# A change to a kernel

A Trainium2 kernel in raw Bass. Each change is traced through the code before it is run; then its result is given, and at the end why.

## The inputs

From the reference program:

~~~python
kernel_name = 'mk_perceiver_d1_seqx_r4_b5f8c8'
~~~

The reference program's inputs, by name, type and shape:

~~~text
x: float32 [64, 32, 256]
ctx_768: float32 [64, 257, 192]
L0_xattn_Wq: float32 [256, 256]
L0_xattn_bq: float32 [256]
L0_xattn_Wk: float32 [192, 256]
L0_xattn_bk: float32 [256]
L0_xattn_Wv: float32 [192, 256]
L0_xattn_bv: float32 [256]
L0_xattn_Wo: float32 [256, 256]
L0_xattn_bo: float32 [256]
L0_attn_W: float32 [256, 256]
L0_attn_proj: float32 [256]
L0_attn_concat_w: float32 [256, 512]
L0_attn_concat_b: float32 [256]
L0_ffn_Wg: float32 [8, 256]
L0_ffn_W1: float32 [8, 1024, 256]
L0_ffn_b1: float32 [8, 1024]
L0_ffn_Wo: float32 [256, 512]
L0_ffn_bo: float32 [256]
~~~

## The kernel

This version passes the check below. Parts that the changes do not touch are left out, as marked.

~~~python
from contextlib import ExitStack
import numpy as np
import concourse.bass as bass
from concourse import mybir
ALU = mybir.AluOpType
ACT = mybir.ActivationFunctionType
AX = mybir.AxisListType
F32 = mybir.dt.float32
F32R = mybir.dt.float32r
F16 = mybir.dt.float16
# ... lines 11 to 17 stand in the diff
EPS = 1e-5
NEG = float(np.finfo(np.float32).min)
E, HF = 8, 512
NPAIR = T // 2
# ... lines 22 to 38 left out
def constants():
    p = np.arange(128)
    c = np.zeros((128, C_END), np.float32)
    c[:, C_ID:C_ID + 128] = np.eye(128)
    c[:, C_GM:C_GM + 2] = (p[:, None] // 16) % 2 == np.arange(2)
    c[:, C_OM:C_OM + 4] = p[:, None] // 32 == np.arange(4)
    c[:, C_R:C_R + 32] = p[:, None] % 32 == np.arange(32)
    c[:, C_MN:C_MN + 64] = np.where(np.arange(64) < (p % 64)[:, None], 0.0, NEG)
    c[:, C_M01] = (p % 64) >= 2
    c[:, C_M01 + 1] = (p % 64) < 2
    c[:, C_IOTA:C_IOTA + 8] = np.arange(8)
    c[:, C_U:C_U + 128] = p[:, None] < np.arange(128)
    c[:, C_I128:C_I128 + 128] = np.arange(128)
    c[:, C_ONE:C_ONE + 128] = 1.0
    c[:, C_PE] = np.where(p % 32 < 8, p % 32, -1)
    c[:, C_TH:C_TH + 16] = 128.0 * np.arange(16)
    c[:, C_TOK:C_TOK + 16] = 128 * np.arange(16) + p[:, None]
# ... lines 56 to 70 stand in the diff
        def sem(name):
            return ctx.enter_context(nc.semaphore(name))
        S4 = ctx.enter_context(nc.psum_tensor("scores", [128, 4, 512], F32))
        B = [S4[:, i, :] for i in range(4)]
        B += [ctx.enter_context(nc.psum_tensor(f"bank{i}", [128, 512], F32)) for i in range(4, 8)]
# ... lines 76 to 78 left out
        def put(name, shape, dt=F32):
            size = 2 if dt == F16 else 4
            for n in shape[1:]:
                size *= n
            size = -(-size // 32) * 32
            at, end = top[0]
            assert at + size <= end, (name, at + size - end)
            top[0][0] += size
            return nc.alloc_sbuf_tensor_at(name, shape, dt, offset=at)
# ... lines 88 to 90 left out
        bcol = put("bcol", [128, 8])
# ... lines 92 to 108 left out
        OT = put("OT", [128, 2, NT])
# ... lines 110 to 119 left out
        s_w3 = sem("s_w3")
# ... lines 121 to 138 left out
        s_vxe = sem("s_vxe")
        s_vd = sem("s_vd")
        s_vt = [sem(f"s_vt{i}") for i in range(4)]
        s_v1 = sem("s_v1")
        s_base = sem("s_base")
        s_basee = sem("s_basee")
        s_xbb = sem("s_xbb")
        s_ws = sem("s_ws")
# ... lines 147 to 153 stand in the diff
        s_s = sem("s_s")
        s_cl = sem("s_cl")
        s_nm = sem("s_nm")
        s_ex = sem("s_ex")
        s_t = sem("s_t")
# ... lines 159 to 165 stand in the diff
        s_br = sem("s_br")
        w_d = [sem("w_d0"), sem("w_d1")]
        w_h = sem("w_h")
        w_l = sem("w_l")
        w_s = [sem("w_s0"), sem("w_s1")]
# ... lines 171 to 178 left out
        c256 = put("c256", [128, 2, T])
        PT = put("PT", [128, 2, 2, 4, 128])
# ... lines 181 to 211 stand in the diff
            if 0 <= i < 48 and i % 16 == 6:
                uses += [(("t", i // 16 + 1, k), s_t0e, 2 * (i // 16 + 1) + k + 1) for k in range(2)]
            if 0 <= i < 48 and i % 16 == 7:
                uses += [(("q", i // 16 + 1, m), s_qe, 2 * (i // 16 + 1) + m + 1) for m in range(2)]
        spot = {u[0]: n for n, u in enumerate(uses)}
        def held(*key):
            return B[4 + spot[key] % 3]
# ... lines 219 to 222 left out
        with nc.Block() as block:
            @block.sync
            def _(sp):
# ... lines 226 to 232 left out
                sp.dma_start(bcol[:, :], d["bcol"]).then_inc(s_c, 16)
# ... lines 234 to 238 left out
                def load_ctx(j):
                    if j >= 2:
                        sp.wait_ge(s_lo, 2 * (j - 1))
                    s = s_cx[j % 2]
                    src = d["ctxT"]
                    sp.dma_start(cx[:, j % 2, 0, :, :], src[2 * j:2 * j + 2, 0:128, :].rearrange("b p n -> p b n")).then_inc(s, 16)
                    for h in range(2):
                        sp.dma_start(cx[64 * h:64 * h + 64, j % 2, 1, :, :],
                                     src[2 * j:2 * j + 2, 128:192, :].rearrange("b p n -> p b n")).then_inc(s, 16)
                load_ctx(0)
                sp.dma_start(c256[:, 0, :], d["c256"][0:128, :]).then_inc(s_w3, 16)
# ... lines 250 to 284 stand in the diff
                        load_x((7, 15).index(j) + 2)
                    if j == 3:
# ... lines 287 to 297 left out
                        sp.dma_start(xb[64:128, :, :], xbd[1]).then_inc(s_xb, 16)
            @block.gpsimd
# ... lines 300 to 307 stand in the diff
                    if c == 0:
                        g.wait_ge(s_ep, 2)
                    g.tensor_tensor(rs[:, k], mv[:, k, 1], epw[:, 0, k], ALU.add).then_inc(s_ep, 1)
# ... lines 311 to 313 left out
                def wlow(n, h):
                    g.wait_ge(s_wsh, n + 1)
                    hi, lo = whalves(n)
                    c = slice(256 * h, 256 * h + 256)
                    g.tensor_tensor(lo[:, c], wA[:, n % 2, c], hi[:, c].bitcast(F32), ALU.subtract).then_inc(s_wsd, 1)
                    g.wait_ge(s_wsd, 2 * n + h + 1)
                rstd(0)
                def split(j, n):
# ... lines 322 to 327 left out
                    if n < 2:
                        g.tensor_scalar(hA[:, b, n, :, :], cx[:, b, n, :, :], 1.0, 1.0, ALU.mult, ALU.mult
                                        ).then_inc(s_hi, 1)
                    elif n == 2:
                        g.wait_ge(s_hi, 2 * j + 2)
                        g.tensor_tensor(lA[:, b, :, :], cx[:, b, 0, :, :], hA[:, b, 0, :, :].bitcast(F32), ALU.subtract
                                        ).then_inc(s_lo, 1)
                    else:
                        g.wait_ge(s_lo, 2 * j + 1)
                        g.tensor_tensor(hA[64:128, b, 1, :, :], cx[64:128, b, 1, :, :],
                                        hA[64:128, b, 1, :, :].bitcast(F32), ALU.subtract).then_inc(s_lo, 1)
                        g.wait_ge(s_lo, 2 * j + 2)
                def spread(i):
                    if i % 16 == 0:
                        g.wait_ge(s_qe, 2 * (i // 16) + 2)
                    if i >= 2:
                        g.wait_ge(s_s, 2 * (i - 1))
                    g.tensor_tensor(QF[:, i % 2, :, :].rearrange("p m (h q) -> p m h q", h=2),
                                    qT[:, :, NQ * i:NQ * i + NQ].unsqueeze(2).broadcast_to([128, 2, 2, NQ]),
                                    gm.unsqueeze(1).unsqueeze(3).broadcast_to([128, 2, 2, NQ]), ALU.mult
                                    ).then_inc(s_qb, 1)
# ... lines 349 to 368 stand in the diff
                for n in (2, 3):
                    split(1, n)
                for i in range(T + 2):
                    if i + 1 < T:
# ... lines 373 to 393 stand in the diff
                        m = (10, 12, 14, 16, 30, 32).index(i)
                        wlow(m // 2, m % 2)
# ... lines 396 to 398 left out
                    if 47 <= i < 47 + NTILE:
                        m = i - 47
                        g.tensor_tensor(xb[:, m, :], xb[:, m, :], base[:, :], ALU.add).then_inc(s_xbb, 1)
                        g.wait_ge(s_xbb, m + 1)
            @block.vector
            def _(v):
# ... lines 405 to 411 left out
                def xnorm(c):
                    v.wait_ge(s_mv, 4 * c + 4)
                    v.wait_ge(s_rs, c + 1)
                    for n in range(4 * c, 4 * c + 4):
                        v.tensor_scalar(xa[:, n, :], xa[:, n, :], mv[:, n, 0:1], rs[:, n:n + 1],
                                        ALU.subtract, ALU.mult).then_inc(s_xn, 1)
                def qevac(c):
                    for m in range(2):
                        v.wait_ge(s_q, 2 * c + m + 1)
                        v.tensor_scalar(qT[:, m, 512 * c:512 * c + 512], held("q", c, m)[:, :], bcol[:, m:m + 1], 0.25,
                                        ALU.add, ALU.mult).then_inc(s_qe, 1)
# ... lines 423 to 426 left out
                v.tensor_copy(wH[:, :, :], wA[:, :, :]).then_inc(s_wh, 1)
                v.wait_ge(s_wh, 1)
# ... lines 429 to 436 stand in the diff
                    v.wait_ge(s_s, 2 * i + p + 1)
                    if i >= 2:
                        v.wait_ge(s_t, 2 * (i - 2) + p + 1)
                        v.wait_ge(s_tm, i - 1)
                    v.tensor_scalar(Pm[:, i % 2, 2 * p:2 * p + 2, :], S4[:, 2 * p:2 * p + 2, 0:NK], -CLAMP, CLAMP,
                                    ALU.max, ALU.min).then_inc(s_cl, 1)
                def negmax(i, p):
                    v.wait_ge(s_cl, 2 * i + p + 1)
                    v.tensor_reduce(nm[:, i % 2, 2 * p:2 * p + 2], Pm[:, i % 2, 2 * p:2 * p + 2, :], AX.X, ALU.max,
                                    negate=True).then_inc(s_nm, 1)
                def ptevac(i):
                    v.wait_ge(s_t, 2 * i + 2)
                    if i >= 2:
# ... lines 450 to 469 stand in the diff
                    v.tensor_copy(bR[:, 0:C], bcc[:, 1, :]).then_inc(s_br, 1)
                    v.wait_ge(s_br, 1)
                    v.tensor_tensor(bt[:, :], bcc[:, 1, :], bR[:, 0:C].bitcast(F32), ALU.subtract).then_inc(s_br, 1)
                    v.wait_ge(s_br, 2)
                    v.tensor_scalar(bR[:, C:2 * C], bR[:, 0:C].bitcast(F32), ident[:, 0:1], None, ALU.mult
                                    ).then_inc(s_br, 1)
                    v.wait_ge(s_br, 3)
                    v.scalar_tensor_tensor(out=bR[:, 0:C], in0=bt[:, :], scalar=ident[:, 1:2],
# ... lines 478 to 495 stand in the diff
                            stats(c)
                        if i % 16 == 4:
# ... lines 498 to 503 left out
            def _(a):
                def qchunk(c):
                    for k in range(2):
# ... lines 507 to 509 left out
                        a.activation(xnT[:, k, :], held("t", c, k)[:, :], ACT.Copy).then_inc(s_t0e, 1)
                qchunk(0)
                for j in range(2):
# ... lines 513 to 532 stand in the diff
                    if i >= 2:
                        a.wait_ge(s_o, i - 1)
                    a.activation(PT[:, i % 2, 0, :, :].rearrange("p a b -> p (a b)"), held("p", i, 0)[:, :], ACT.Copy
# ... lines 536 to 551 stand in the diff
                    if i + 1 < T:
                        vevac(i + 1)
# ... lines 554 to 565 stand in the diff
                        a.activation(whalves(n)[0], wA[:, n % 2, :], ACT.Copy).then_inc(s_wsh, 1)
            @block.tensor
            def _(t):
                t.wait_ge(s_c, 48)
                def take(*key):
                    n = spot[key]
                    if n >= 3:
                        _, s, val = uses[n - 3]
                        t.wait_ge(s, val)
                    return B[4 + n % 3]
# ... lines 576 to 596 left out
                def kproj(i, m):
                    b = take("k", i, m)
                    t.wait_ge(s_lo, 2 * (i // 2 + 1))
                    for e, (c, w) in enumerate(terms((i // 2) % 2, i % 2)):
                        mm = t.matmul(b[:, 0:NKP], w[:, 128 * m:128 * m + 128], c, start=(e == 0), stop=(e == 4))
                    mm.then_inc(s_k, 1)
                def vproj(i):
# ... lines 604 to 606 left out
                            mm = t.matmul(b[:, C * c:C * c + C], x[:, 128 * c:128 * c + 128], w[:, C:2 * C],
                                          start=(e == 0), stop=(e == 4))
# ... lines 609 to 615 stand in the diff
                        r = slice(32 * g, 32 * g + 32)
                        for m in range(2):
                            mm = t.matmul(B[g][64 * m:64 * m + 64, 0:NKP], QF[r, i % 2, m, :], kT[r, i % 2, m, :],
                                          start=True, stop=True, skip_group_check=True)
                        if g % 2:
                            mm.then_inc(s_s, 1)
                def transp(i, p):
                    b = take("p", i, p)
                    t.wait_ge(s_ex, 4 * i + 2 * p + 2)
                    for gg in range(2):
                        for c in range(2):
                            o = 256 * gg + 128 * c
# ... lines 628 to 659 stand in the diff
                t.wait_ge(s_w, 16 * 6)
                t.wait_ge(s_w3, 16 * 5)
                for k in range(2):
                    K = 128 - 64 * k
                    mm = t.matmul(B[0][0:T, 0:C], c256[0:K, k, :], wA[0:K, k, C:2 * C], start=(k == 0), stop=(k == 1))
                mm.then_inc(s_vx, 1)
                for k in range(2):
                    mm = t.matmul(B[1][:, 0:C], bcol[:, 4 + k:5 + k].broadcast_to([128, 128]), Wo[:, k, :],
# ... lines 668 to 676 stand in the diff
                    if i + 1 < T:
                        for p in range(2):
                            kproj(i + 1, p)
# ... lines 680 to 688 stand in the diff
                            transp(i - 1, p)
# ... lines 690 to 754 left out
        uses = [(("y", 0, h), u_x, h + 1) for h in range(2)]
        for k in range(6):
            c = k - 1
            if 0 <= c < 4:
                uses += [(("h", c, m), u_he, 2 * c + m + 1) for m in range(2)]
            if k < 4:
                uses += [(("t", k, h), u_tl, 2 * k + h + 1) for h in range(2)]
            if 0 <= c < 4:
                uses += [(("s", c), u_l, c + 1)]
            if k + 1 < 4:
                uses += [(("y", k + 1, h), u_x, 2 * (k + 1) + h + 1) for h in range(2)]
            if 0 <= c < 4:
                uses += [(("Y", c, h), u_ye, 2 * c + h + 1) for h in range(2)]
                uses += [(("ay", c, h), u_z, 2 * c + h + 1) for h in range(2)]
                uses += [(("at", c), u_ate, c + 1)]
            c = k - 2
            if 0 <= c < 4:
                uses += [(("t3", c, h), f_hi, 2 * c + h + 1) for h in range(2)]
                uses += [(("g", c), f_gl, c + 1)]
        place = {u[0]: n for n, u in enumerate(uses)}
        def bank(*key):
            return B[place[key] % 8]
        with nc.Block() as block:
            @block.sync
# ... lines 779 to 792 stand in the diff
                load_expert(5)
# ... lines 794 to 801 left out
            def _(t):
                t.wait_ge(s_ote, T)
# ... lines 804 to 806 left out
                def take(*key):
                    n = place[key]
                    if n >= 8:
                        _, s, val = uses[n - 8]
# ... lines 811 to 918 left out
            def _(v):
# ... lines 920 to 926 left out
                def first(c):
                    for h in range(2):
                        v.wait_ge(u_y, 2 * c + h + 1)
                        j = 4 * c + 2 * h
                        v.tensor_tensor(xb[:, j:j + 2, :], bank("y", c, h)[:, :].rearrange("p (a c) -> p a c", a=2),
                                        xb[:, j:j + 2, :], ALU.add).then_inc(u_x, 1)
# ... lines 933 to 938 left out
                def lowered(c):
                    if c >= 2:
                        v.wait_ge(u_o, 2 * (c - 1))
                    for h in range(2):
                        v.wait_ge(u_te, 2 * c + h + 1)
                        v.tensor_tensor(xTl[:, c % 2, h, :], bank("t", c, h)[:, :], xTh[:, c % 2, h, :].bitcast(F32),
                                        ALU.subtract).then_inc(u_tl, 1)
                def kept(c):
                    v.wait_ge(u_xn, 4 * c + 4)
                    v.scalar_tensor_tensor(out=xb[:, 4 * c:4 * c + 4, :], in0=xn[:, :, :], scalar=m10,
                                           in1=xb[:, 4 * c:4 * c + 4, :], op0=ALU.mult, op1=ALU.add).then_inc(u_b2, 1)
# ... lines 950 to 958 left out
                def weighted(c):
# ... lines 960 to 964 left out
                    for h in range(2):
                        r = slice(64 * h, 64 * h + 64)
                        v.tensor_tensor(Ab[r, :, 64 * h:64 * h + 64], L[r, :, :],
                                        sm[r, 2, :].unsqueeze(2).broadcast_to([64, 4, 64]), ALU.mult).then_inc(u_a, 1)
                def third(c):
                    v.wait_ge(u_b2, c + 1)
                    for h in range(2):
                        v.wait_ge(u_z, 2 * c + h + 1)
                        j = 4 * c + 2 * h
                        v.scalar_tensor_tensor(out=xb[:, j:j + 2, :],
                                               in0=zs[:, h, :].rearrange("p (a c) -> p a c", a=2), scalar=m01,
                                               in1=xb[:, j:j + 2, :], op0=ALU.mult, op1=ALU.add).then_inc(u_x3, 1)
# ... lines 977 to 982 left out
                def gate(c):
# ... lines 984 to 989 left out
                    v.tensor_tensor(gl[:, k, :], gl[:, k, :], bc(gs[:, 0, k]), ALU.subtract).then_inc(f_gs, 1)
                def choose(c):
# ... lines 992 to 1007 left out
                    for j in range(4 * c, 4 * c + 4):
                        v.tensor_tensor(cum[:, j + 1, :], cum[:, j, :], Mk[:, j, :], ALU.add).then_inc(u_cum, 1)
# ... lines 1010 to 1015 left out
                v.wait_ge(s_ote, T)
# ... lines 1017 to 1038 left out
            def _(g):
                g.wait_ge(s_ote, T)
                g.memset(Ab[:, :, :], 0.0).then_inc(u_az, 1)
                def scales(n, c, moments, step, done):
                    k = slice(4 * c, 4 * c + 4)
                    g.wait_ge(moments, 4 * c + 4)
                    g.tensor_tensor(rs[:, k], mv[:, k, 1], epw[:, 0, k], ALU.add).then_inc(step, 1)
                    g.tensor_scalar(nb[:, n, k], mv[:, k, 0], -1.0, 1.0, ALU.mult, ALU.mult).then_inc(step, 1)
                    g.wait_ge(step, 3 * c + 2)
                    g.tensor_tensor(rs[:, k], rs[:, k], epw[:, 1, k], ALU.pow).then_inc(step, 1)
                    g.wait_ge(step, 3 * c + 3)
                    g.tensor_tensor(nb[:, n, k], nb[:, n, k], rs[:, k], ALU.mult).then_inc(done, 1)
# ... lines 1051 to 1057 left out
            def _(a):
                a.wait_ge(s_ote, T)
# ... lines 1060 to 1083 left out
                def highs(c):
                    if c >= 2:
                        a.wait_ge(u_o, 2 * (c - 1))
                    for h in range(2):
                        a.wait_ge(u_t, 2 * c + h + 1)
                        a.activation(xTh[:, c % 2, h, :], bank("t", c, h)[:, :], ACT.Copy).then_inc(u_te, 1)
                def exps(c):
# ... lines 1091 to 1093 left out
                    for j in range(4):
                        a.activation(L[:, j, :], L[:, j, :], ACT.Exp, bias=sm[:, 0, j:j + 1],
                                     accum_out=sm[:, 1, j:j + 1]).then_inc(u_ex, 1)
# ... lines 1097 to 1115 left out
                def gate_in(c):
                    for h in range(2):
# ... lines 1118 to 1120 left out
                        a.activation(gh[:, h, :], bank("t3", c, h)[:, :], ACT.Copy).then_inc(f_hi, 1)
                def gate_exp(c):
                    a.wait_ge(f_gs, c + 1)
                    a.activation(gl[:, 4 * c:4 * c + 4, :], gl[:, 4 * c:4 * c + 4, :], ACT.Exp).then_inc(f_ge, 1)
# ... lines 1125 to 1159 left out
        gg = put("gg", [128, 2, 512])
# ... lines 1161 to 1211 left out
        with nc.Block() as block:
            @block.sync
            def _(sp):
# ... lines 1215 to 1217 left out
                for i in range(NS):
                    sp.wait_ge(e_g, i + 1)
                    sp.dma_start(g_d[128 * i:128 * i + 128, :], gg[:, i % 2, :]).then_inc(e_gd[i % 2], 16)
# ... lines 1221 to 1253 left out
            def glu(v, i):
# ... lines 1255 to 1270 left out
                v.tensor_tensor(gg[:, i % 2, :], gg[:, i % 2, :], sg[:, i % 2, :], ALU.mult).then_inc(e_g, 1)
            def final(v, j):
# ... lines 1273 to 1275 left out
                v.tensor_tensor(fo[:, j % 4, :], B[4 + j % 4][:, 0:C], xb[:, j, :], ALU.add).then_inc(c_f, 1)
            @block.vector
            def _(v):
# ... lines 1279 to 1325 left out
                v.tensor_scalar(ew[:, 0, :], tf[0:1, :], 4096.0, None, ALU.mult).then_inc(r_ew, 1)
                v.tensor_scalar(ew[:, 1, :], tf[0:1, :], 1024.0, None, ALU.mult).then_inc(r_ew, 1)
                v.wait_ge(r_i, 32)
                v.tensor_copy(inv[:, :], B[1][:, 0:40]).then_inc(r_iv, 1)
                link(v.tensor_tensor(gs[:, 0, :], cmb[:, 0, :], cmb[:, 1, :], ALU.add))
                for i in range(NS):
# ... lines 1332 to 1337 left out
                    if i >= 2 and i - 2 < NTILE:
                        n = i - 2
                        v.scalar_tensor_tensor(out=xb[:, n, :], in0=bcc[:, 2, :], scalar=gs[:, 0, n:n + 1],
                                               in1=xb[:, n, :], op0=ALU.mult, op1=ALU.add).then_inc(r_b3, 1)
                glu(v, NS - 1)
                v.wait_ge(r_b3, NTILE)
                for j in range(NTILE):
# ... lines 1345 to 1350 left out
                    v.scalar_tensor_tensor(out=zc[:, j % 2, :], in0=cg[:, j % 4, 1, :], scalar=cmb[:, 1, j:j + 1],
                                           in1=zc[:, j % 2, :], op0=ALU.mult, op1=ALU.add).then_inc(c_z, 1)
# ... lines 1353 to 1357 left out
            def _(a):
# ... lines 1359 to 1370 left out
                for j in range(NTILE):
# ... lines 1372 to 1374 left out
                    a.activation(zT[:, j % 2, :], B[j % 2][:, :], ACT.Copy).then_inc(c_te, 1)
            @block.tensor
            def _(t):
# ... lines 1378 to 1382 left out
                t.matmul(B[0][:, 128:136], cst[:, C_ONE:C_ONE + 128], cum[:, NTILE, :], start=True, stop=True,
                         skip_group_check=True).then_inc(r_p, 1)
# ... lines 1385 to 1426 left out
                for j in range(NTILE):
# ... lines 1428 to 1432 left out
                    for m in range(4):
                        mm = t.matmul(B[4 + j % 4][:, 0:C], zT[:, j % 2, 128 * m:128 * m + 128], WoT[:, m, :],
                                      start=(m == 0), stop=(m == 3))
                    mm.then_inc(c_o, 1)
def bcast(ap, n):
    return bass.AP(tensor=ap.tensor, offset=ap.offset, ap=[[0, n]] + list(ap.ap))
def kernel(**inputs):
    import concourse.bacc as bacc
    from concourse.bass_utils import run_bass_kernel_spmd
# ... lines 1442 to 1448 stand in the diff
        "cst": constants(),
# ... lines 1450 to 1460 stand in the diff
        "cwT": a["L0_attn_concat_w"].T.reshape(2, 256, 256).transpose(1, 0, 2),
        "WgT": a["L0_ffn_Wg"].T,
        "W1T": a["L0_ffn_W1"].transpose(0, 2, 1),
        "b1": a["L0_ffn_b1"],
        "fWoT": a["L0_ffn_Wo"].T,
    }
# ... lines 1467 to 1473 stand in the diff
    build(nc, d, out, vx_d, w1_d, y_d, g_d)
    r = run_bass_kernel_spmd(nc, [{"in_" + k: v for k, v in arrays.items()}], core_ids=[0])
    return r.results[0]["out"]
~~~

## The check

Each version is built for the chip and then run in the instruction-level simulator with its race detector on. The run must end, and the outputs must be finite and agree with the reference within bounds. A version can fail by a data race, a semaphore race, a deadlock, NaN or inf, wrong values, a read of memory that it has not written, or a refusal by the build. The simulator fills memory that was never written with NaN and refuses most reads of bytes that still belong to an earlier tile.

## Change 1, to the kernel above

~~~diff
--- before.py
+++ after.py
@@ -11,7 +11,7 @@
 I32 = mybir.dt.int32
 T, NQ, C, CK, NK = 64, 32, 256, 192, 257
 NKP = 258
-VC = 33
+VC = 32
 NT = T * NQ
 NTILE = NT // 128
 CLAMP = 10000.0
@@ -56,15 +56,10 @@
     return c
 def head_rows():
     p = np.arange(128)
-    r = np.zeros((128, 2, 2, NQ), np.float32)
-    for hh in range(2):
-        for half in range(2):
-            r[:, hh, half, :] = (((p // 64 == half) & ((p // 32) % 2 == hh))[:, None]
-                                 & (p[:, None] % 32 == np.arange(NQ)))
-    return r.reshape(128, 2, 2 * NQ)
-def head_order():
-    half, g, hh, dd = np.meshgrid(np.arange(2), np.arange(4), np.arange(2), np.arange(16), indexing="ij")
-    return (half * 128 + g * 32 + hh * 16 + dd).transpose(0, 2, 1, 3).reshape(-1)
+    r = np.zeros((128, 96), np.float32)
+    r[:, 0:64] = (p[:, None] // 64 == np.arange(64) // 32) & (p[:, None] % 32 == np.arange(64) % 32)
+    r[:, 64:96] = (p[:, None] // 32) % 2 == np.arange(32) // 16
+    return r
 def build(nc, d, out, vx_d, w1_d, y_d, g_d):
     ctx = ExitStack()
     with ctx:
@@ -147,7 +142,7 @@
         s_wsh = sem("s_wsh")
         s_wsd = sem("s_wsd")
         s_k = sem("s_k")
-        s_ke = sem("s_ke")
+        s_ke = [sem("s_ke0"), sem("s_ke1")]
         s_v = sem("s_v")
         s_ve = sem("s_ve")
         s_qb = sem("s_qb")
@@ -159,7 +154,6 @@
         s_pte = [sem("s_pte0"), sem("s_pte1")]
         s_tm = sem("s_tm")
         s_o = sem("s_o")
-        s_oa = sem("s_oa")
         s_rc = sem("s_rc")
         s_m = sem("s_m")
         s_ote = sem("s_ote")
@@ -181,31 +175,33 @@
         Pm = put("Pm", [128, 2, 4, NK])
         kT = put("kT", [128, 2, 2, NKP])
         QF = put("QF", [128, 2, 2, 2 * NQ])
-        Vs = put("Vs", [128, 4, 2, 8, VC])
-        vx = put("vx", [T, 2, 4, VC])
-        R2 = put("R2", [128, 2, 2 * NQ])
+        Vs = put("Vs", [128, 3, 2, 8, 48])
+        vx = put("vx", [T, 2, 2, 4, VC])
+        R2 = put("R2", [128, 96])
         wst = [put("wst0", [128, 1024])]
         whl = [put("whl0", [128, 2, 1024], F32R)]
-        bt = put("bt", [128, C])
         area(139, 207.75)
         cx = put("cx", [128, 2, 2, 2, NKP])
         hA = put("hA", [128, 2, 2, 2, NKP], F32R)
         lA = put("lA", [128, 2, 2, NKP], F32R)
         Vt = put("Vt", [128, T, 4, VC])
         tm = put("tm", [128, 2, 4, VC])
-        Os = put("Os", [128, 2, 4, VC])
-        Mb = put("Mb", [128, 2, 2, 4, 16])
-        rc = put("rc", [128, 2, 4])
+        Mb = put("Mb", [128, 2, 4, VC])
+        su = put("su", [128, 2, 4])
+        rr = put("rr", [128, 2, 2 * NQ])
         nm = put("nm", [128, 2, 4])
         wst.append(put("wst1", [128, 1024]))
         whl.append(put("whl1", [128, 2, 1024], F32R))
+        bt = put("bt", [128, C])
         xa = xb
         gm = cst[:, C_GM:C_GM + 2]
         pO = B[7]
+        take_row = R2[:, 0:64]
+        own_head = R2[:, 64:96]
         uses = [(("t", 0, k), s_t0e, k + 1) for k in range(2)] + [(("q", 0, m), s_qe, m + 1) for m in range(2)]
         for i in range(-1, T + 1):
             if i + 1 < T:
-                uses += [(("k", i + 1, p), s_ke, 2 * (i + 1) + p + 1) for p in range(2)]
+                uses += [(("k", i + 1, p), s_ke[p], i + 2) for p in range(2)]
                 uses += [(("v", i + 1), s_ve, i + 2)]
             if 1 <= i:
                 uses += [(("p", i - 1, p), s_pte[p], i) for p in range(2)]
@@ -250,35 +246,36 @@
                 sp.dma_start(c256[0:64, 1, :], d["c256"][128:192, :]).then_inc(s_w3, 16)
                 sp.dma_start(Wo[:, :, :], d["xWo"].rearrange("(k p) n -> p k n", p=128)).then_inc(s_w3, 16)
                 sp.dma_start(bcc[:, :, :], bcast(d["brow"], 128)).then_inc(s_w3, 16)
-                sp.dma_start(R2[:, :, :], d["r2"]).then_inc(s_w3, 16)
+                sp.dma_start(R2[:, :], d["r2"]).then_inc(s_w3, 16)
                 load_ctx(1)
                 load_ctx(2)
-                sp.wait_ge(s_vxe, 1)
+                sp.wait_ge(s_vxe, 2)
                 sp.wait_ge(s_v1, 2)
-                sp.dma_start(vx_d, vx[:, :, :, :].rearrange("p a b c -> p (a b c)")).then_inc(s_vd, 16)
+                sp.dma_start(vx_d, vx[:, :, :, :, :].rearrange("p a h b c -> p (a h b c)")).then_inc(s_vd, 16)
                 sp.wait_ge(s_vd, 16)
                 def load_tails(c):
-                    for h in range(2):
-                        sp.dma_start(Vt[64 * h:64 * h + 64, 16 * c:16 * c + 16, :, :].rearrange("p t a b -> p t (a b)"),
-                                     bass.AP(tensor=vx_d.tensor, offset=16 * c * 8 * VC + h * 4 * VC,
-                                             ap=[[0, 64], [8 * VC, 16], [1, 4 * VC]])).then_inc(s_vt[c], 16)
+                    for h in range(4):
+                        sp.dma_start(Vt[32 * h:32 * h + 32, 16 * c:16 * c + 16, :, :].rearrange("p t a b -> p t (a b)"),
+                                     bass.AP(tensor=vx_d.tensor, offset=16 * c * 16 * VC + h * 4 * VC,
+                                             ap=[[0, 32], [16 * VC, 16], [1, 4 * VC]])).then_inc(s_vt[c], 16)
                 def load_piece(q):
                     if q >= 2:
-                        sp.wait_ge(w_l, q - 1)
+                        sp.wait_ge(w_l, 2 * (q - 1))
                     sp.dma_start(wst[q % 2][:, :], d["W1T"][q // 2, 128 * (q % 2):128 * (q % 2) + 128, :]
                                  ).then_inc(w_d[q % 2], 16)
                 def store_split(q):
-                    sp.wait_ge(w_l, q + 1)
+                    sp.wait_ge(w_l, 2 * q + 2)
                     sp.dma_start(w1_d[q // 2, :, :, q % 2, :], whl[q % 2][:, :, :].bitcast(F32)).then_inc(w_s[q % 2], 16)
                 load_tails(0)
                 load_x(1)
                 xbd = d["x"].rearrange("t (n b) c -> b t n c", b=2)
-                for j in range(3, NPAIR):
-                    load_ctx(j)
-                    if 0 <= j - 8 < 2 * E:
-                        store_split(j - 8)
-                    if 0 <= j - 6 < 2 * E:
-                        load_piece(j - 6)
+                for j in range(3, NPAIR + 5):
+                    if j < NPAIR:
+                        load_ctx(j)
+                    if j >= 6 and j % 2 == 0:
+                        store_split((j - 6) // 2)
+                    if j % 2 and j < 4 * E + 3:
+                        load_piece((j - 3) // 2)
                     if j in (5, 12, 20):
                         load_tails((5, 12, 20).index(j) + 1)
                     if j in (7, 15):
@@ -300,8 +297,8 @@
             def _(g):
                 g.memset(epw[:, 0, :], EPS).then_inc(s_ep, 1)
                 g.memset(epw[:, 1, :], -0.5).then_inc(s_ep, 1)
-                g.memset(vx[:, :, :, 32:33], 1.0).then_inc(s_v1, 1)
-                g.memset(Vs[:, :, :, :, 32:33], 1.0).then_inc(s_v1, 1)
+                g.memset(vx[:, :, :, :, :], 0.0).then_inc(s_v1, 1)
+                g.memset(Vs[:, :, :, :, :], 0.0).then_inc(s_v1, 1)
                 def rstd(c):
                     k = slice(4 * c, 4 * c + 4)
                     g.wait_ge(s_mv, 4 * c + 4)
@@ -349,20 +346,27 @@
                 def tailpart(i):
                     g.wait_ge(s_ex, 4 * i + 4)
                     if i % 16 == 0:
-                        g.wait_ge(s_vt[i // 16], 32)
+                        g.wait_ge(s_vt[i // 16], 64)
                     if i >= 2:
-                        g.wait_ge(s_oa, i - 1)
+                        g.wait_ge(s_o, i - 1)
                     g.tensor_tensor(tm[:, i % 2, :, :], Vt[:, i, :, :],
                                     Pm[:, i % 2, :, NK - 1].unsqueeze(2).broadcast_to([128, 4, VC]), ALU.mult
                                     ).then_inc(s_tm, 1)
-                def norm(i):
-                    g.wait_ge(s_rc, i + 1)
-                    if i >= 2:
-                        g.wait_ge(s_o, i)
-                    g.tensor_tensor(Mb[:, i % 2, :, :, :],
-                                    Os[:, i % 2, :, 0:32].rearrange("p g (h c) -> p h g c", h=2),
-                                    rc[:, i % 2, :].unsqueeze(1).unsqueeze(3).broadcast_to([128, 2, 4, 16]), ALU.mult
-                                    ).then_inc(s_m, 1)
+                def sums(i):
+                    g.tensor_tensor(Mb[:, i % 2, :, :], own_head.unsqueeze(1).broadcast_to([128, 4, VC]),
+                                    su[:, i % 2, :].unsqueeze(2).broadcast_to([128, 4, VC]), ALU.mult).then_inc(s_m, 1)
+                def piece(q, step):
+                    if step == 0:
+                        g.wait_ge(w_d[q % 2], 16 * (q // 2 + 1))
+                        if q >= 2:
+                            g.wait_ge(w_s[q % 2], 16 * (q // 2))
+                        g.tensor_scalar(whl[q % 2][:, 0, :], wst[q % 2][:, :], 1.0, 1.0, ALU.mult, ALU.mult
+                                        ).then_inc(w_h, 1)
+                    else:
+                        g.wait_ge(w_h, q + 1)
+                        c = slice(512 * (step - 1), 512 * step)
+                        g.tensor_tensor(whl[q % 2][:, 1, c], wst[q % 2][:, c], whl[q % 2][:, 0, c].bitcast(F32),
+                                        ALU.subtract).then_inc(w_l, 1)
                 for n in (2, 3):
                     split(0, n)
                 spread(0)
@@ -373,21 +377,16 @@
                         spread(i + 1)
                     if 1 <= i <= T:
                         tailpart(i - 1)
+                        sums(i - 1)
                     j, n = (i + 3) // 2 if i % 2 else (i + 2) // 2, 0 if i % 2 else 2
                     go = 2 <= j < NPAIR
                     if go:
                         split(j, n)
-                    if i >= 2:
-                        norm(i - 2)
                     if go:
-                        if n == 2:
-                            g.wait_ge(s_m, i - 1)
                         split(j, n + 1)
-                    q = (i - 9) // 2
-                    if i % 2 and 0 <= q < 2 * E:
-                        g.wait_ge(w_h, q + 1)
-                        g.tensor_tensor(whl[q % 2][:, 1, :], wst[q % 2][:, :], whl[q % 2][:, 0, :].bitcast(F32),
-                                        ALU.subtract).then_inc(w_l, 1)
+                    q, step = (i - 3) // 4, (i - 3) % 4
+                    if 0 <= q < 2 * E and step < 3:
+                        piece(q, step)
                     if i % 16 == 2 and i < 48:
                         rstd(i // 16 + 1)
                     if i in (10, 12, 14, 16, 30, 32):
@@ -429,8 +428,11 @@
                 v.tensor_tensor(wL[:, :, :], wA[:, :, :], wH[:, :, :].bitcast(F32), ALU.subtract).then_inc(s_wl, 1)
                 qevac(0)
                 v.wait_ge(s_vx, 1)
-                v.tensor_copy(vx[:, :, :, 0:32], B[0][0:T, 0:C].rearrange("p (a g c) -> p a g c", g=4, a=2)
-                              ).then_inc(s_vxe, 1)
+                v.wait_ge(s_v1, 1)
+                for h in range(2):
+                    v.tensor_copy(vx[:, :, h, :, 16 * h:16 * h + 16],
+                                  B[0][0:T, 0:C].rearrange("p (a g h c) -> p a g h c", h=2, g=4, a=2)[:, :, :, h, :]
+                                  ).then_inc(s_vxe, 1)
                 v.wait_ge(s_base, 1)
                 v.tensor_tensor(base[:, :], B[1][:, 0:C], bcc[:, 0, :], ALU.add).then_inc(s_basee, 1)
                 def clip(i, p):
@@ -450,20 +452,20 @@
                         v.wait_ge(s_o, i - 1)
                     v.tensor_copy(PT[:, i % 2, 1, :, :].rearrange("p a b -> p (a b)"), held("p", i, 1)[:, :]
                                   ).then_inc(s_pte[1], 1)
-                def total(i):
+                def kevac(i):
+                    v.wait_ge(s_k, 2 * i + 2)
+                    if i >= 2:
+                        v.wait_ge(s_s, 2 * (i - 1))
+                    v.tensor_scalar(kT[:, i % 2, 1, :], held("k", i, 1)[:, 0:NKP], bcol[:, 3:4], None, ALU.add
+                                    ).then_inc(s_ke[1], 1)
+                def result(i):
+                    o = 128 * (i % 2)
                     v.wait_ge(s_o, i + 1)
-                    v.wait_ge(s_tm, i + 1)
-                    if i >= 2:
-                        v.wait_ge(s_m, i - 1)
-                    v.tensor_tensor(Os[:, i % 2, :, :].rearrange("p a b -> p (a b)"), pO[:, 0:4 * VC],
-                                    tm[:, i % 2, :, :].rearrange("p a b -> p (a b)"), ALU.add).then_inc(s_oa, 1)
-                def recip(i):
-                    v.wait_ge(s_oa, i + 1)
-                    v.reciprocal(rc[:, i % 2, :], Os[:, i % 2, :, 32]).then_inc(s_rc, 1)
-                def otevac(i):
-                    v.wait_ge(s_o, i + 2)
-                    v.tensor_copy(OT[:, :, :].rearrange("p m (b t) -> p m b t", t=T)[:, :, :, i],
-                                  pO[:, 256:320].rearrange("p (m q) -> p m q", m=2)).then_inc(s_ote, 1)
+                    v.reciprocal(rr[:, i % 2, :], pO[:, o + 64:o + 128]).then_inc(s_rc, 1)
+                    v.wait_ge(s_rc, i + 1)
+                    v.tensor_tensor(OT[:, :, :].rearrange("p m (b t) -> p m b t", t=T)[:, :, :, i],
+                                    pO[:, o:o + 64].rearrange("p (m q) -> p m q", m=2),
+                                    rr[:, i % 2, :].rearrange("p (m q) -> p m q", m=2), ALU.mult).then_inc(s_ote, 1)
                 def bias_rows():
                     v.wait_ge(s_w3, 16 * 5)
                     v.tensor_copy(oneR[:, :], cst[:, C_ONE:C_ONE + 128])
@@ -478,18 +480,18 @@
                                            in1=bR[:, C:2 * C].bitcast(F32), op0=ALU.mult, op1=ALU.add).then_inc(s_br, 1)
                     v.wait_ge(s_br, 4)
                     v.tensor_copy(bR[:, C:2 * C], bR[:, 0:C].bitcast(F32)).then_inc(s_br, 1)
+                kevac(0)
                 for i in range(T + 3):
                     if 2 <= i < T + 2:
                         ptevac(i - 2)
+                    if i >= 3:
+                        result(i - 3)
                     if i < T:
                         for p in range(2):
                             clip(i, p)
+                            if p == 0 and i + 1 < T:
+                                kevac(i + 1)
                             negmax(i, p)
-                    if 2 <= i < T + 2:
-                        total(i - 2)
-                        recip(i - 2)
-                    if i >= 3:
-                        otevac(i - 3)
                     if i < 48:
                         c = i // 16 + 1
                         if i % 16 == 2:
@@ -513,20 +515,21 @@
                     a.wait_ge(s_cx[j], 48)
                     for n in range(2):
                         a.activation(hA[:, j, n, :, :], cx[:, j, n, :, :], ACT.Copy).then_inc(s_hi, 1)
-                def kevac(i, m):
-                    a.wait_ge(s_k, 2 * i + m + 1)
+                def kevac(i):
+                    a.wait_ge(s_k, 2 * i + 1)
                     if i >= 2:
                         a.wait_ge(s_s, 2 * (i - 1))
-                    a.activation(kT[:, i % 2, m, :], held("k", i, m)[:, 0:NKP], ACT.Identity, bias=bcol[:, 2 + m:3 + m]
-                                 ).then_inc(s_ke, 1)
+                    a.activation(kT[:, i % 2, 0, :], held("k", i, 0)[:, 0:NKP], ACT.Identity, bias=bcol[:, 2:3]
+                                 ).then_inc(s_ke[0], 1)
                 def vevac(i):
                     a.wait_ge(s_v, i + 1)
                     if i == 0:
                         a.wait_ge(s_v1, 2)
-                    if i >= 4:
-                        a.wait_ge(s_o, i - 3)
-                    a.activation(Vs[:, i % 4, :, :, 0:32],
-                                 held("v", i)[:, :].rearrange("p (c g e) -> p c g e", c=2, g=8), ACT.Copy
+                    if i >= 3:
+                        a.wait_ge(s_o, i - 2)
+                    w = Vs[:, i % 3, :, :, :].rearrange("p c g (h e) -> p (c g) h e", h=3)
+                    a.activation(w[:, :, 0:3:2, :],
+                                 held("v", i)[:, :].rearrange("p (n h e) -> p n h e", h=2, e=16), ACT.Copy
                                  ).then_inc(s_ve, 1)
                 def ptevac(i):
                     a.wait_ge(s_t, 2 * i + 1)
@@ -536,16 +539,17 @@
                                  ).then_inc(s_pte[0], 1)
                 def exps(i, g):
                     a.wait_ge(s_nm, 2 * i + g // 2 + 1)
-                    a.activation(Pm[:, i % 2, g, :], Pm[:, i % 2, g, :], ACT.Exp, bias=nm[:, i % 2, g:g + 1]
-                                 ).then_inc(s_ex, 1)
+                    if g == 0 and i >= 2:
+                        a.wait_ge(s_m, i - 1)
+                    a.activation(Pm[:, i % 2, g, :], Pm[:, i % 2, g, :], ACT.Exp, bias=nm[:, i % 2, g:g + 1],
+                                 accum_out=su[:, i % 2, g:g + 1]).then_inc(s_ex, 1)
                 for i in range(-1, T + 2):
                     if 2 <= i:
                         ptevac(i - 2)
                     if i in (7, 23, 39):
                         qchunk(i // 16 + 1)
                     if i + 1 < T:
-                        kevac(i + 1, 0)
-                        kevac(i + 1, 1)
+                        kevac(i + 1)
                     if 0 <= i < T:
                         exps(i, 0)
                         exps(i, 1)
@@ -554,12 +558,6 @@
                     if 0 <= i < T:
                         exps(i, 2)
                         exps(i, 3)
-                    q = (i - 8) // 2
-                    if i % 2 == 0 and 0 <= q < 2 * E:
-                        a.wait_ge(w_d[q % 2], 16 * (q // 2 + 1))
-                        if q >= 2:
-                            a.wait_ge(w_s[q % 2], 16 * (q // 2))
-                        a.activation(whl[q % 2][:, 0, :], wst[q % 2][:, :], ACT.Copy).then_inc(w_h, 1)
                     if i in (9, 11, 29):
                         n = (9, 11, 29).index(i)
                         a.wait_ge([s_w2, s_w2, s_ws][n], [48, 48, 16][n])
@@ -609,7 +607,8 @@
                     mm.then_inc(s_v, 1)
                 def scores(i):
                     t.wait_ge(s_qb, i + 1)
-                    t.wait_ge(s_ke, 2 * i + 2)
+                    t.wait_ge(s_ke[0], i + 1)
+                    t.wait_ge(s_ke[1], i + 1)
                     if i:
                         t.wait_ge(s_cl, 2 * i)
                     for g in range(4):
@@ -628,32 +627,27 @@
                             mm = t.transpose(b[:, o:o + 128], Pm[:, i % 2, 2 * p + gg, 128 * c:128 * c + 128], ident)
                     mm.then_inc(s_t, 1)
                 def weigh(i):
-                    t.wait_ge(s_ve, i + 1)
-                    if i >= 1:
-                        t.wait_ge(s_oa, i)
+                    o = 128 * (i % 2)
+                    t.wait_ge(s_tm, i + 1)
                     if i >= 2:
                         t.wait_ge(s_ote, i - 1)
-                    first = True
+                    t.matmul(pO[:, o:o + 64], tm[:, i % 2, :, :].rearrange("p g c -> p (g c)"), take_row,
+                             start=True, stop=False, skip_group_check=True)
+                    t.wait_ge(s_m, i + 1)
+                    t.matmul(pO[:, o + 64:o + 128], Mb[:, i % 2, :, :].rearrange("p g c -> p (g c)"), take_row,
+                             start=False, stop=True, skip_group_check=True)
+                    t.wait_ge(s_ve, i + 1)
                     for p in range(2):
                         t.wait_ge(s_pte[p], i + 1)
-                        for gg in range(2):
-                            g = 2 * p + gg
-                            for c in range(2):
-                                for h in range(2):
-                                    r = slice(64 * h, 64 * h + 64)
-                                    mm = t.matmul(pO[r, VC * g:VC * g + VC], PT[:, i % 2, p, 2 * gg + c, r],
-                                                  Vs[:, i % 4, c, 4 * h + g, :], start=first, stop=(c == 1),
-                                                  skip_group_check=True)
-                                first = False
-                    return mm
-                def gather(i):
-                    t.wait_ge(s_m, i + 1)
-                    if i == T - 1:
-                        t.wait_ge(s_ote, i)
-                    for hh in range(2):
-                        mm = t.matmul(pO[64 * hh:64 * hh + 64, 256:320],
-                                      Mb[:, i % 2, hh, :, :].rearrange("p g c -> p (g c)"), R2[:, hh, :],
-                                      start=True, stop=True, skip_group_check=True)
+                    for c in range(2):
+                        for m in range(2):
+                            for h in range(2):
+                                for g in range(4):
+                                    q = 64 * m + 32 * h
+                                    mm = t.matmul(pO[32 * g:32 * g + 32, o + 32 * m:o + 32 * m + 32],
+                                                  Vs[:, i % 3, c, 4 * m + g, 16 * h:16 * h + 32],
+                                                  PT[:, i % 2, g // 2, 2 * (g % 2) + c, q:q + 32],
+                                                  start=False, stop=(c == 1 and h == 1), skip_group_check=True)
                     return mm
                 qturn(0)
                 qproj(0)
@@ -668,9 +662,9 @@
                                   start=(k == 0), stop=(k == 1))
                 mm.then_inc(s_base, 1)
                 t.wait_ge(s_wl, 1)
-                for i in range(-1, T + 3):
+                for i in range(-1, T + 2):
                     if i == 0:
-                        t.wait_ge(s_vxe, 1)
+                        t.wait_ge(s_vxe, 2)
                         t.wait_ge(s_basee, 1)
                     if 0 <= i < T:
                         scores(i)
@@ -680,9 +674,6 @@
                         vproj(i + 1)
                     if 2 <= i < T + 2:
                         mm = weigh(i - 2)
-                    if i >= 3:
-                        mm = gather(i - 3)
-                    if i >= 2:
                         mm.then_inc(s_o, 1)
                     if 1 <= i <= T:
                         for p in range(2):
@@ -779,14 +770,14 @@
             def _(sp):
                 sp.wait_ge(s_ote, T)
                 def load_expert(e):
+                    for p in range(2):
+                        sp.wait_ge(w_s[p], 16 * (e + 1))
                     sp.dma_start(W1[:, 4096 * e:4096 * e + 4096].bitcast(F32), w1_d[e].rearrange("p a k n -> p (a k n)")
                                  ).then_inc(w_r, 16)
                 def store_y(c):
                     sp.wait_ge(f_yn, 4 * c + 4)
                     sp.dma_start(y_d.rearrange("(n p) c -> p n c", p=128)[:, 4 * c:4 * c + 4, :], yn[:, :, :]
                                  ).then_inc(f_yd, 16)
-                for p in range(2):
-                    sp.wait_ge(w_s[p], 128)
                 for e in range(5):
                     load_expert(e)
                 sp.wait_ge(u_y, 8)
@@ -1442,7 +1433,6 @@
     nc = bacc.Bacc("TRN2", target_bir_lowering=False, num_devices=1)
     a = {k: np.asarray(v) for k, v in inputs.items()}
     ctx = a["ctx_768"]
-    order = head_order()
     col = lambda v: v.reshape(-1, 128).T
     arrays = {
         "x": a["x"],
@@ -1450,11 +1440,11 @@
         "Wq": a["L0_xattn_Wq"],
         "Wk": a["L0_xattn_Wk"],
         "Wv": a["L0_xattn_Wv"],
-        "xWo": a["L0_xattn_Wo"][order],
+        "xWo": a["L0_xattn_Wo"],
         "r2": head_rows(),
         "ctxT": np.concatenate([ctx, ctx[:, -1:]], axis=1).transpose(0, 2, 1),
         "c256": ctx[:, NK - 1, :].T,
-        "bcol": np.concatenate([col(a["L0_xattn_bq"]), col(a["L0_xattn_bk"]), col(a["L0_xattn_bv"][order]),
+        "bcol": np.concatenate([col(a["L0_xattn_bq"]), col(a["L0_xattn_bk"]), col(a["L0_xattn_bv"]),
                                 col(a["L0_attn_proj"])], axis=1),
         "brow": np.stack([a["L0_xattn_bo"], a["L0_attn_concat_b"], a["L0_ffn_bo"]]),
         "aW": a["L0_attn_W"],
@@ -1467,7 +1457,7 @@
     arrays = {k: np.ascontiguousarray(v) for k, v in arrays.items()}
     d = {k: nc.dram_tensor("in_" + k, v.shape, F32, kind="ExternalInput").ap() for k, v in arrays.items()}
     out = nc.dram_tensor("out", [T, NQ, C], F32, kind="ExternalOutput").ap()
-    vx_d = nc.dram_tensor("vx_d", [T, 8 * VC], F32, kind="Internal").ap()
+    vx_d = nc.dram_tensor("vx_d", [T, 16 * VC], F32, kind="Internal").ap()
     w1_d = nc.dram_tensor("w1_d", [E, 128, 2, 2, 1024], F32, kind="Internal").ap()
     y_d = nc.dram_tensor("y_d", [NT, C], F32, kind="Internal").ap()
     g_d = nc.dram_tensor("g_d", [NS * 128, HF], F32, kind="Internal").ap()
~~~

### Trace

1. Hunks in order.
- VC goes 33→32. head_rows becomes [128,96], and head_order goes.
- s_ke splits in two, and s_oa goes.
- Vs becomes [128,3,2,8,48] and vx [T,2,2,4,32]. bt moves; Os and rc give way to su and rr; Mb changes shape.
- SP: tails load in four blocks, and the piece loads and stores are re-paced.
- Pool: memsets of 0.0, `sums` for `norm`, and `piece` takes over the hi copies.
- Vector: vx copies, half of kevac, and `result` for total, recip and otevac.
- Scalar: the other half of kevac, strided vevac, exps with accum_out.
- Tensor: weigh rewritten on bank 7 with o = 128*(i%2); gather goes.
- load_expert gains w_s waits; the host reorder goes.

2. Space. The area from 139 to 207.75 KiB holds 70400 bytes. The sum is cx 8256, hA 8256, lA 4128, Vt 32768, tm 1024, Mb 1024, su 32, rr 512, nm 32, wst1 4096, whl1 8192, bt 1024 = 69344, which fits. The preceding area grows by 768+992-128-1024 = 608 bytes. Its start is in omitted lines, so its total cannot be formed.

3. Does the new layout compute the same result? Each Vs slot is V0 in 0:16, zeros in 16:32 and V1 in 32:48. `16 * h:16 * h + 32` gives [V0,0] or [0,V1], so output rows 32g+16h+dd receive only head h. PT column q = 64m+32h matches the score row order. vx flattens as (a,h,g,c), and block h'=2a+h lands at partitions 32h'. take_row folds h while keeping m and the query. Mb places su on rows with c//16 = h. OT rows are then in natural Wo order, matching the removed `[order]`.

4. Could unwritten bytes be read? The middle of each Vs slot and the other half of each vx slot come from the memsets. vevac(0) waits `s_v1, 2`, the vx copies wait `s_v1, 1`, and the vx memset is the first of the two Pool increments. The tail store waits `s_vxe, 2`. su is complete when tailpart's `s_ex, 4 * i + 4` has passed, and sums follows it on Pool. All are written before being read.

5. Accumulation bits in bank 7. The tm matmul has start=True with 128 output rows, so it clears every quadrant's bits in the bank and writes o:o+64. The Mb matmul, start=False, finds clear bits at o+64 and overwrites. The 32 value matmuls then add at o:o+64. The other half's group finished earlier, and clearing bits does not clear data; the Trainium skill's PSUM page states this. The sums are therefore intact.

6. Reuse of tm, Mb, su and Pm. tailpart(i) waits `s_o, i - 1`, hence weigh(i-2), before overwriting slot i%2 of tm, and sums(i) follows. exps(i,0) waits `s_m, i - 1`, hence sums(i-2). clip keeps s_t and s_tm. Vs slot i%3 waits `s_o, i - 2`, hence weigh(i-3). These close.

7. Expert pieces. piece(q) runs at Pool trips 4q+3, 4q+4 and 4q+5: 3 to 5 for q=0, 63 to 65 for q=15, inside range(66). load_piece(q) runs at SP j=2q+3 and store_split(q) at j=2q+6, ending at j=36 of range(37). w_l rises twice per piece, matching `2 * (q - 1)` and `2 * q + 2`. load_expert(e) asks 16*(e+1) on both w_s, the stores of pieces 2e and 2e+1. No cycle appears here.

8. Does kevac on Vector create a cycle? At Vector trip i, kevac(i+1) needs kproj(i+1,1) from Tensor trip i, which reuses the bank of ("p",i-2,0), drained by Scalar. Ordinary trips progress. Around trip 8, k(9,1) reuses ("q",1,0), which qevac on Vector drains. The call of qevac(1) is in omitted lines, so that case cannot be settled.

9. Who reads bank 7 while weigh writes it? Old weigh(i) waited `s_oa, i`, so total(i-1) had finished reading, as well as s_ote for the gathered half. The s_oa wait is gone. New weigh(i) has `t.wait_ge(s_ote, i - 1)`, which covers result(0) to result(i-2) only. result(i-1) reads pO at the other 128 columns. Byte ranges differ: for i=1, weigh(1) writes 128:256 while result(0) reads 0:128. Both halves are in the same 2 KiB bank, on all four quadrants.

10. Does another wait order result(i-1) before weigh(i)? s_tm, s_m and s_ve come from Pool and Scalar. `s_pte[1], i + 1` comes from Vector's ptevac(i) at Vector trip i+2, and result(i-1) is issued after that ptevac in the same trip. Earlier in Tensor trip i+2, vproj(i+3) also waits s_pte[1] = i+1 through its bank, again before result(i-1). scores(i+2) needs clip(i+1,1) and kevac(i+2), both from Vector trip i+1. Nothing orders the pair.

11. Is the overlap real? In the middle trips vproj's matmuls stand between, so the read may finish first. At i=63, Tensor trip 65 has no scores, kproj or vproj. weigh(63) waits for s_pte[1] = 64, then issues 32 matmuls into bank 7. On that same increment Vector goes on to result(62), whose s_o of 63 is already met, and reads bank 7 with a reciprocal, then a tensor_tensor. The accesses run together. The tm matmul of weigh(63), gated only by s_tm, s_m and s_ote = 62, is not ordered with that read either. The Trainium skill's PSUM page says a TensorE write and a VectorE read in one bank and quadrant collide even at disjoint columns, with no hardware arbitration.

12. Remaining places. result's tensor_tensor has one PSUM input, with rr in SBUF, and waits s_rc before reading rr. rr[i%2] is reused two trips later on the same engine; the s_rc wait orders reciprocals, and later trips' waits on s_o follow weigh's `s_ote, i - 1`, which closes that reuse. The next block waits `s_ote, T` before touching bank 7.

13. Weighing: the arithmetic and the slot reuse hold. The unordered pair in bank 7, weigh(i) against result(i-1), exists from i=1 and overlaps at i=63. A bank conflict is the expected first failure. The unseen qevac position leaves some chance of a hang, and a check that compares only bytes would let the version through.

Verdict before the run: it fails with a data race (chance of passing: 27 in 100).

### Result

The version failed with a data race.

~~~text
PsumBankConflict: PSUM bank conflict (core 0): PE WRITE(bank7) and the earlier DVE READ(bank7) both use PSUM bank 7, partitions 0-31, and nothing orders them: the earlier instruction is DVE instruction #46 and engine PE is only synchronized with DVE instructions through #45.
Prior Instruction I-1291 : DVE Reciprocal wait:S[s_o]>=1 out=[dt.float32@rr_97_set:[[128, 128], [1, 64]]] in=[dt.float32@bank7_set+64:[[512, 128], [1, 64]]]  update:S[s_rc]++1
Current Instruction I-4161 :  PE Matmult wait:S[s_tm]>=2 out=[dt.float32@bank7_set+128:[[512, 128], [1, 64]]] in=[dt.float32@R2_87_set:[[96, 128], [1, 64]], dt.float32@tm_94_set+128:[[256, 128], [1, 128]]] start_tensor_calc=True stop_tensor_calc=False tile_size=(128, 128) tile_position=(0, 0) 
~~~

## Trying a fix

Step 9 found it: DVE instruction #46 is `result(0)`'s `v.reciprocal`, while PE, synchronized through #45, starts `weigh(1)`'s `tm` matmul in bank 7 after `wait:S[s_tm]>=2`. The replacement wait must cover `result(i-1)`: `s_ote` of i, from i=1.

~~~diff
--- before.py
+++ after.py
@@ -630,6 +630,6 @@
                     o = 128 * (i % 2)
                     t.wait_ge(s_tm, i + 1)
-                    if i >= 2:
-                        t.wait_ge(s_ote, i - 1)
+                    if i >= 1:
+                        t.wait_ge(s_ote, i)
                     t.matmul(pO[:, o:o + 64], tm[:, i % 2, :, :].rearrange("p g c -> p (g c)"), take_row,
                              start=True, stop=False, skip_group_check=True)
~~~

`result(i-1)` raises `s_ote` to i after both reads, so `weigh(i)` starts with bank 7 free. It needs only `weigh(i-1)` and Vector work fed by earlier Tensor trips, so the wait adds no cycle among printed lines. Two hidden risks remain: `qevac(1)` placed after `kevac(9)` would hang, and the shorter `w_s` waits may let an expert load meet a store. The odds stay favourable. Chance of passing: 77 in 100.

The patched version passed the check.

The run confirms that `t.wait_ge(s_ote, i)` from i=1 closes the conflict, in the simulator only; the patched version was not run on a chip. It cures the fault and gives up the overlap of weigh(i) with result(i-1), so the alternating column halves no longer buy any. Neither feared failure appeared: the hang rested on the left-out place of `qevac(1)`, the expert load on left-out placements. No other printed place needs mending.

## Why change 1 failed

The deciding rule is the PSUM page's in the Trainium skill: a TensorE write and a VectorE read of one bank and quadrant collide even at disjoint columns, without arbitration. Before the change, weigh(i) waited `s_oa, i` from i=1, which put total(i-1)'s read first, and `s_ote, i - 1` covered the gathered half. A chip would be harmed wherever the two coincide. Whether they coincide at i=1 is not run; at i=63 it is likely.

The trace in hindsight. The forecast was right. Steps 9 and 10 decided it.

One slip, in step 11: the tm matmul is "gated only by s_tm, s_m and s_ote = 62". `t.wait_ge(s_m, i + 1)` stands after that matmul and gates the Mb matmul; the tm matmul has `s_tm` and `s_ote` as its own waits. The missing order is unaffected.

Step 11's overlap at i=63 is not run; the checker stopped at weigh(1), where the missing order sufficed.

Steps 2 and 8 left the preceding area's total and the place of qevac(1) open, in left-out lines. The failing version was built and ran, and the patched version keeps both parts and passes, so neither stops the build or the simulated run.

To carry over. When a change splits one PSUM bank into column halves to overlap TensorE writes with VectorE reads, check the order by bank and quadrant: a write and a read that share both must be ordered one way or the other, whichever half each touches. Here the writer waited only for the last read of its own half.
